# A change to a kernel

A Trainium2 kernel in Tile for eight cores. Each change is traced through the code before it is run; then its result is given, and at the end why.

## The inputs

From the reference program:

~~~python
kernel_name = 'mk_sandwich_d2_jaxref_r8_40702d'
~~~

The reference program's inputs, by name, type and shape, before any split over the cores:

~~~text
L0_attn_hidden_states: bfloat16 [2, 512, 256]
L0_attn_Wq: bfloat16 [256, 2048]
L0_attn_Wk: bfloat16 [256, 2048]
L0_attn_Wv: bfloat16 [256, 2048]
L0_attn_Wo: bfloat16 [2048, 256]
L0_attn_bo: bfloat16 [256]
L0_ffn_router_w: bfloat16 [256, 8]
L0_ffn_gate_w: bfloat16 [8, 256, 256]
L0_ffn_up_w: bfloat16 [8, 256, 256]
L0_ffn_down_w: bfloat16 [8, 256, 256]
L0_ffn_shared_gate_w: bfloat16 [256, 256]
L0_ffn_shared_up_w: bfloat16 [256, 256]
L0_ffn_shared_down_w: bfloat16 [256, 256]
L1_attn_Wqkv: bfloat16 [256, 384]
L1_attn_bqkv: bfloat16 [384]
L1_attn_Wo: bfloat16 [256, 256]
L1_attn_bo: bfloat16 [256]
L1_ffn_router_w: bfloat16 [256, 8]
L1_ffn_gate_w: bfloat16 [8, 256, 256]
L1_ffn_up_w: bfloat16 [8, 256, 256]
L1_ffn_down_w: bfloat16 [8, 256, 256]
L1_ffn_shared_gate_w: bfloat16 [256, 256]
L1_ffn_shared_up_w: bfloat16 [256, 256]
L1_ffn_shared_down_w: bfloat16 [256, 256]
~~~

## The kernel

This version passes the check below.

~~~python
from concourse import mybir
import concourse.bass as bass
from contextlib import ExitStack
F32 = mybir.dt.float32
BF = mybir.dt.bfloat16
FH = mybir.dt.float16
ALU = mybir.AluOpType
ACT = mybir.ActivationFunctionType
ET = mybir.EngineType
G = [list(range(8))]
EPS = 1e-5
KVS = 1.0 / 16.0
def input_shard_spec():
    hs = ("core_b", "hbm")
    return {
        "L0_attn_hidden_states": ("core_a", None, None),
        "L0_attn_Wk": (None, hs),
        "L0_attn_Wv": (None, hs),
    }
def kernel(tc, ins, outs):
    with tc.manual_schedule(engines={ET.PE, ET.Activation, ET.DVE, ET.Pool}):
        body(tc, ins, outs)
def body(tc, ins, outs):
    nc = tc.nc
    V, S, T, P, SY = nc.vector, nc.scalar, nc.tensor, nc.gpsimd, nc.sync
    with ExitStack() as ctx:
        cst = ctx.enter_context(tc.sbuf_pool(name="cst", bufs=1))
        hp_ = ctx.enter_context(tc.sbuf_pool(name="hp", bufs=3))
        def ct(name, shape, dt=FH):
            return cst.tile(shape, dt, name=name)
        pool = {}
        def pt_(name="pa"):
            return pool["p"].tile([128, 512], F32, name=name, tag="r", bufs=pool["n"])
        def keep(name):
            return pool["p"].tile([128, 512], F32, name=name, tag="k" + name, bufs=1)
        x = ins["L0_attn_hidden_states"]
        xb = ct("xb", [128, 4, 256], BF)
        xr = x[0].rearrange("(t p) d -> p t d", p=128)
        SY.dma_start(out=xb[:, 0:2], in_=xr[:, 0:2])
        wkv = ct("wkv", [128, 2, 1024], BF)
        S.dma_start(out=xb[:, 2:4], in_=xr[:, 2:4])
        SY.dma_start(out=wkv[:, :, 0:512], in_=ins["L0_attn_Wk"].rearrange("(k p) n -> p k n", p=128))
        S.dma_start(out=wkv[:, :, 512:1024], in_=ins["L0_attn_Wv"].rearrange("(k p) n -> p k n", p=128))
        wq = ct("wq", [128, 2, 2048], BF)
        SY.dma_start(out=wq[:], in_=ins["L0_attn_Wq"].rearrange("(k p) n -> p k n", p=128))
        wo = ct("wo", [128, 16, 256], BF)
        rwb = ct("rwb", [128, 4, 8], BF)
        for i, L in enumerate(("L0", "L1")):
            SY.dma_start(out=rwb[:, 2 * i:2 * i + 2], in_=ins[L + "_ffn_router_w"].rearrange("(k p) n -> p k n", p=128))
        wqkv = ct("wqkv", [128, 2, 384], BF)
        SY.dma_start(out=wqkv[:], in_=ins["L1_attn_Wqkv"].rearrange("(k p) n -> p k n", p=128))
        SY.dma_start(out=wo[:], in_=ins["L0_attn_Wo"].rearrange("(k p) n -> p k n", p=128))
        brow = ct("brow", [128, 896], BF)
        def load_ffn(L):
            w = {}
            gu = ct(L + "gu", [128, 9, 2, 2, 256], BF)
            dn = ct(L + "dn", [128, 9, 2, 256], BF)
            SY.dma_start(out=gu[:, 8, 0], in_=ins[L + "_ffn_shared_gate_w"].rearrange("(k p) n -> p k n", p=128))
            SY.dma_start(out=gu[:, 8, 1], in_=ins[L + "_ffn_shared_up_w"].rearrange("(k p) n -> p k n", p=128))
            SY.dma_start(out=dn[:, 8], in_=ins[L + "_ffn_shared_down_w"].rearrange("(k p) n -> p k n", p=128))
            for e in range(8):
                for q, nm in ((0, "gate"), (1, "up")):
                    SY.dma_start(out=gu[:, e, q], in_=ins[L + "_ffn_%s_w" % nm][e].rearrange("(k p) n -> p k n", p=128))
                SY.dma_start(out=dn[:, e], in_=ins[L + "_ffn_down_w"][e].rearrange("(k p) n -> p k n", p=128))
            w["gu"], w["dn"] = gu, dn
            return w
        zer = ct("zer", [128, 512], BF)
        V.memset(zer[:], 0.0)
        identf = ct("identf", [128, 128], F32)
        P.memset(identf[:], 0.0)
        P.affine_select(out=identf[:], in_=identf[:], compare_op=ALU.not_equal, fill=1.0, base=0,
                        pattern=[[-1, 128]], channel_multiplier=1)
        junk = ct("junk", [128, 8], F32)
        S.activation(out=junk[:], in_=zer[:, 0:8], func=ACT.Silu)
        mhalf = ct("mhalf", [128, 8], F32)
        V.memset(mhalf[:], -0.5)
        phalf = ct("phalf", [128, 1], F32)
        V.memset(phalf[:], 0.5)
        stt = ct("stt", [128, 13, 2, 6], F32)
        V.memset(stt[:, :, 1, :], 0.0)
        V.memset(stt[:, :, 1, 2:3], 256 * EPS)
        va = ct("va", [128, 4, 4, 2, 65])
        V.memset(va[:, :, :, :, 64:65], 1.0)
        pid_v = V.partition_id()
        ident = ct("ident", [128, 128])
        nident = ct("nident", [128, 128])
        V.tensor_scalar(out=nident[:], in0=identf[:], scalar1=-1.0, scalar2=None, op0=ALU.mult)
        V.tensor_copy(ident[:], identf[:])
        hident = ct("hident", [128, 128])
        P.memset(brow[:], 0.0)
        iota8 = ct("iota8", [128, 8], F32)
        P.iota(iota8[:], pattern=[[1, 8]], base=0, channel_multiplier=0, allow_small_or_imprecise_dtypes=True)
        stA = ExitStack()
        pool["p"] = stA.enter_context(tc.psum_pool(name="psA", bufs=1))
        pool["n"] = 5
        pool["w"] = "w"
        def warm(n, dep=None, cols=512):
            w = pool["p"].tile([128, 512], F32, name="warm", tag=pool["w"], bufs=pool["n"] if pool["w"] == "r" else 1)
            for i in range(n):
                T.matmul(out=w[0:128 if dep is None else dep.shape[1], 0:cols], lhsT=zer[:, 0:128] if dep is None else dep,
                         rhs=zer[:, 0:cols], start=True, stop=True)
        warm(8)
        si = [0]
        def ln_stats(src, nm, pw=True):
            i = si[0]
            si[0] += 1
            V.bn_stats(out=stt[:, i, 0, :], in_=src)
            mv = ct(nm + "mv", [128, 2], F32)
            V.bn_aggr(out=mv[:], in_=stt[:, i])
            rs = ct(nm + "rs", [128, 1], F32)
            P.tensor_tensor(out=rs[:], in0=mv[:, 1:2], in1=mhalf[:, 0:1], op=ALU.pow)
            return mv, rs
        def transp(dst, src_tiles, eng, nm, dt=FH, idn=None):
            pt = pt_("pt" + nm)
            pv = pt[:].bitcast(dt) if dt != F32 else pt[:]
            n = len(src_tiles)
            for i, s_ in enumerate(src_tiles):
                T.transpose(out=pv[:, i * 128:(i + 1) * 128], in_=s_, identity=(idn or ident)[:])
            if eng is S:
                S.copy(out=dst, in_=pv[:, 0:n * 128])
            else:
                V.tensor_copy(dst, pv[:, 0:n * 128])
        own = pid_v % 4
        b4 = (pid_v // 4) * 4
        mvA = ct("mvA", [128, 4, 2], F32)
        rsA = ct("rsA", [128, 4], F32)
        xn = ct("xn", [128, 4, 256])
        xT = ct("xT", [128, 4, 2, 128])
        def bn(t):
            V.bn_stats(out=stt[:, t, 0, :], in_=xb[:, t])
        def agg(t):
            V.bn_aggr(out=mvA[:, t], in_=stt[:, t])
            if t == 0:
                V.tensor_scalar(out=xn[:, t], in0=xb[:, t], scalar1=mvA[:, t, 0:1], scalar2=None, op0=ALU.subtract)
            else:
                S.activation(out=xn[:, t], in_=xb[:, t], func=ACT.Identity, scale=-1.0, bias=mvA[:, t, 0:1])
            if t % 2:
                P.tensor_tensor(out=rsA[:, t - 1:t + 1], in0=mvA[:, t - 1:t + 1, 1], in1=mhalf[:, 0:2], op=ALU.pow)
        si[0] = 4
        bn(0)
        agg(0)
        bn(1)
        bn(2)
        agg(1)
        bn(3)
        agg(2)
        agg(3)
        ka = ct("ka", [128, 4, 512])
        pkk = [keep("pkk0"), keep("pkk1")]
        pool["n"] = 5
        def trA(t):
            pt = pt_("ptA")
            for k in range(2):
                T.matmul(out=pt[:, k * 128:k * 128 + 128], lhsT=xn[:, t, k * 128:k * 128 + 128], rhs=(nident if t else ident)[:], start=True, stop=True)
            dst = xT[:, t].rearrange("p k n -> p (k n)")
            if t in (1, 2):
                V.tensor_copy(dst, pt[:, 0:256])
            else:
                S.copy(out=dst, in_=pt[:, 0:256])
        def kvproj(t):
            pk = pt_("pk")
            pvs = [pt_("pv")] if t < 3 else [pt_("pv"), pt_("pv")]
            n = 512 // len(pvs)
            for dk in range(2):
                T.matmul(out=pk[:], lhsT=xT[:, t, dk], rhs=wkv[:, dk, 0:512], start=dk == 0, stop=dk == 1)
            for i, p in enumerate(pvs):
                for dk in range(2):
                    T.matmul(out=p[:, 0:n], lhsT=xT[:, t, dk], rhs=wkv[:, dk, 512 + i * n:512 + (i + 1) * n], start=dk == 0, stop=dk == 1)
            S.activation(out=ka[:, t], in_=pk[:], func=ACT.Relu, scale=rsA[:, t:t + 1])
            for i, p in enumerate(pvs):
                dst = va[:, t, i * n // 128:(i + 1) * n // 128, :, 0:64]
                src = p[:, 0:n].rearrange("p (h a w) -> p h a w", a=2, w=64)
                if i:
                    S.activation(out=dst, in_=src, func=ACT.Copy, scale=rsA[:, t:t + 1])
                else:
                    V.tensor_scalar(out=dst, in0=src, scalar1=rsA[:, t:t + 1], scalar2=None, op0=ALU.mult)
        def kvmm(t):
            for h in range(4):
                T.matmul(out=pkk[h // 2][:, (h % 2) * 130:(h % 2) * 130 + 130], lhsT=ka[:, t, h * 128:(h + 1) * 128],
                         rhs=va[:, t, h].rearrange("p a w -> p (a w)"),
                         start=(t == 0 and h % 2 == 0), stop=t == 3, skip_group_check=True)
        SY.dma_start(out=brow[0:1, 0:256], in_=ins["L0_attn_bo"].rearrange("(o n) -> o n", o=1))
        SY.dma_start(out=brow[0:1, 256:640], in_=ins["L1_attn_bqkv"].rearrange("(o n) -> o n", o=1))
        SY.dma_start(out=brow[0:1, 640:896], in_=ins["L1_attn_bo"].rearrange("(o n) -> o n", o=1))
        e0 = ct("e0", [128, 128], BF)
        P.memset(e0[:], 0.0)
        P.memset(e0[0:1], 1.0)
        onesm = ct("onesm", [128, 128], F32)
        P.memset(onesm[:], 1.0 / 256)
        wqp = ct("wqp", [128, 2, 2, 4, 128], BF)
        wkp = ct("wkp", [128, 2, 2, 128], BF)
        bqp = ct("bqp", [128, 2, 4, 128], BF)
        bkp = ct("bkp", [128, 2, 128], BF)
        for t_ in (wqp, wkp, bqp, bkp):
            P.memset(t_[:], 0.0)
        rwf = {}
        rw0 = {}
        trA(0)
        trA(1)
        kvproj(0)
        trA(2)
        kvproj(1)
        trA(3)
        kvmm(0)
        kvproj(2)
        kvmm(1)
        kvproj(3)
        kvmm(2)
        xTo = ct("xTo", [128, 256])
        V.tensor_copy(xTo[:], xT[:, bass.ds(own, 1)].rearrange("p s k n -> p (s k n)"))
        kvmm(3)
        pay = ct("pay", [128, 4, 65])
        kvall = ct("kvall", [128, 8, 260])
        for b in range(2):
            for hh in range(2):
                src = pkk[b][64 * hh:64 * hh + 64, 0:260].rearrange("p (h w) -> p h w", w=130)[:, :, 65 * hh:65 * hh + 65]
                dst = pay[64 * hh:64 * hh + 64, 2 * b:2 * b + 2]
                if b == 0:
                    V.tensor_scalar(out=dst, in0=src, scalar1=KVS, scalar2=None, op0=ALU.mult)
                else:
                    S.mul(out=dst, in_=src, mul=KVS)
        with tc.collective(replica_groups=G, shared_outs=[kvall[:]], sems=1) as cc:
            inc = cc.remote_dma_broadcast_einops(kvall[:], pay[:].rearrange("p h w -> p (h w)"),
                                                 remote_sem=cc.sems[0], repeat="R p f -> S p R f")
            cc.wait_inc(cc.sems[0], inc, acquire=[kvall[:]])
        qT = ct("qT", [128, 16, 128])
        for i in range(4):
            pq = pt_("pq")
            for k in range(4):
                c = i * 4 + k
                for dk in range(2):
                    T.matmul(out=pq[:, k * 128:(k + 1) * 128], lhsT=wq[:, dk, c * 128:(c + 1) * 128],
                             rhs=xTo[:, dk * 128:dk * 128 + 128], start=dk == 0, stop=dk == 1)
            dst = qT[:, 4 * i:4 * i + 4].rearrange("p a b -> p (a b)")
            if i % 2:
                V.tensor_scalar(out=dst, in0=pq[:], scalar1=0.0, scalar2=None, op0=ALU.max)
            else:
                S.activation(out=dst, in_=pq[:], func=ACT.Relu)
        xo = ct("xo", [128, 256], BF)
        V.tensor_copy(xo[:], xb[:, bass.ds(own, 1)].rearrange("p s n -> p (s n)"))
        clipA = ct("clipA", [128, 1], F32)
        V.tensor_copy(clipA[:], mvA[:, bass.ds(own, 1), 1:2].rearrange("p s n -> p (s n)"))
        P.tensor_tensor(out=clipA[:], in0=clipA[:], in1=phalf[:], op=ALU.pow)
        P.tensor_scalar(out=clipA[:], in0=clipA[:], scalar1=1e-6 * KVS, scalar2=None, op0=ALU.mult)
        V.tensor_scalar(out=hident[:], in0=identf[:], scalar1=0.5, scalar2=None, op0=ALU.mult)
        for i, L in enumerate(("L0", "L1")):
            rw0[L] = ct(L + "rw0", [128, 2, 8], F32)
            V.tensor_copy(rw0[L][:], rwb[:, 2 * i:2 * i + 2])
        for dk in range(2):
            for v in range(2):
                P.tensor_copy(wqp[:, dk, v].rearrange("p r (j d) -> p r j d", d=32)[:, :, :, 0:8],
                              wqkv[:, dk, 0:256].rearrange("p (j v r d) -> p v r j d", v=2, r=4, d=8)[:, v])
                P.tensor_copy(wkp[:, dk, v].rearrange("p (j d) -> p j d", d=32)[:, :, 0:8],
                              wqkv[:, dk, 256:320].rearrange("p (j v d) -> p v j d", v=2, d=8)[:, v])
        for v in range(2):
            P.tensor_copy(bqp[0:1, v].rearrange("p r (j d) -> p r j d", d=32)[:, :, :, 0:8],
                          brow[0:1, 256:512].rearrange("p (j v r d) -> p v r j d", v=2, r=4, d=8)[:, v])
            P.tensor_copy(bkp[0:1, v].rearrange("p (j d) -> p j d", d=32)[:, :, 0:8],
                          brow[0:1, 512:576].rearrange("p (j v d) -> p v j d", v=2, d=8)[:, v])
        W0 = load_ffn("L0")
        wo1 = ct("wo1", [128, 2, 256], BF)
        SY.dma_start(out=wo1[:], in_=ins["L1_attn_Wo"].rearrange("(k p) n -> p k n", p=128))
        W1 = load_ffn("L1")
        warm(3)
        kvs = ct("kvs", [128, 16, 65])
        V.tensor_copy(kvs[:].rearrange("p h w -> p (h w)"), kvall[:, bass.ds(b4, 4)].rearrange("p s f -> p (s f)"))
        pn = [pt_("pn0"), pt_("pn1")]
        for c in range(16):
            for hh in range(2):
                sl = slice(64 * hh, 64 * hh + 64)
                T.matmul(out=pn[hh][:, c:c + 1], lhsT=qT[sl, c], rhs=kvs[sl, c, 64:65], start=True, stop=True)
        nrm = ct("nrm", [128, 2, 16], F32)
        for hh in range(2):
            V.tensor_scalar(out=nrm[:, hh], in0=pn[hh][:, 0:16], scalar1=clipA[:], scalar2=None, op0=ALU.max)
        V.reciprocal(nrm[:], nrm[:])
        on = ct("on", [128, 16, 2, 64])
        oT = ct("oT", [128, 16, 128])
        pool["n"] = 5
        pos = {}
        for q2 in range(2):
            pos[q2] = [pt_("po"), pt_("po")]
            for i in range(8):
                c = q2 * 8 + i
                for hh in range(2):
                    sl = slice(64 * hh, 64 * hh + 64)
                    T.matmul(out=pos[q2][hh][:, i * 64:(i + 1) * 64], lhsT=qT[sl, c], rhs=kvs[sl, c, 0:64], start=True, stop=True)
            for hh in range(2):
                if q2 == 1 and hh == 1:
                    for i in range(8):
                        S.activation(out=on[:, 8 + i, 1], in_=pos[1][1][:, i * 64:(i + 1) * 64], func=ACT.Copy, scale=nrm[:, 1, 8 + i:9 + i])
                    continue
                V.tensor_tensor(out=on[:, q2 * 8:q2 * 8 + 8, hh],
                                in0=pos[q2][hh][:].rearrange("p (h w) -> p h w", w=64),
                                in1=nrm[:, hh, q2 * 8:q2 * 8 + 8].unsqueeze(2).to_broadcast([128, 8, 64]), op=ALU.mult)
        warm(3)
        pr = pt_("pr")
        for i, L in enumerate(("L0", "L1")):
            for dk in range(2):
                T.matmul(out=pr[:, 8 * i:8 * i + 8], lhsT=onesm[:], rhs=rw0[L][:, dk], start=dk == 0, stop=dk == 1)
        pw = keep("pkk0")
        T.matmul(out=pw[:, 0:256], lhsT=e0[:], rhs=brow[:, 0:256], start=True, stop=False)
        for c8 in range(2):
            for h_ in range(2):
                pt = pt_("ptO")
                pv = pt[:, 0:256].bitcast(FH)
                for i in range(4):
                    T.transpose(out=pv[:, i * 128:(i + 1) * 128], in_=on[:, c8 * 8 + h_ * 4 + i].rearrange("p a b -> p (a b)"), identity=ident[:])
                dst = oT[:, c8 * 8 + h_ * 4:c8 * 8 + h_ * 4 + 4].rearrange("p a b -> p (a b)")
                if c8 == h_:
                    V.tensor_copy(dst, pv)
                else:
                    S.copy(out=dst, in_=pv)
        for c in range(16):
            T.matmul(out=pw[:, 0:256], lhsT=oT[:, c], rhs=wo[:, c], start=False, stop=c == 15)
        for i, L in enumerate(("L0", "L1")):
            rwf[L] = ct(L + "rwf", [128, 2, 8], F32)
            V.tensor_tensor(out=rwf[L][:], in0=rw0[L][:], in1=pr[:, 8 * i:8 * i + 8].unsqueeze(1).to_broadcast([128, 2, 8]),
                            op=ALU.subtract)
        bq8 = ct("bq8", [128, 2, 4], F32)
        bk2 = ct("bk2", [128, 2], F32)
        bv = ct("bv", [128, 64], F32)
        def gut(q):
            return pool["p"].tile([128, 512], F32, name="gu%d" % q, tag="gu%d" % q, bufs=3 - q)
        def bias_mm():
            pbq = gut(0)
            for v in range(2):
                for r in range(4):
                    T.matmul(out=pbq[:, v * 4 + r:v * 4 + r + 1], lhsT=bqp[:, v, r], rhs=e0[:, 0:1], start=True, stop=True)
                T.matmul(out=pbq[:, 8 + v:9 + v], lhsT=bkp[:, v], rhs=e0[:, 0:1], start=True, stop=True)
            T.matmul(out=pbq[:, 16:80], lhsT=e0[:], rhs=brow[:, 576:640], start=True, stop=True)
            return pbq
        def bias_copy(pbq):
            V.tensor_copy(bq8[:].rearrange("p v r -> p (v r)"), pbq[:, 0:8])
            V.tensor_copy(bk2[:], pbq[:, 8:10])
            V.tensor_copy(bv[:], pbq[:, 16:80])
        def residual(pw_ap, xprev, nm):
            mv, rs = ln_stats(pw_ap, nm)
            xa = ct(nm + "xa", [128, 256], F32)
            V.scalar_tensor_tensor(out=xa[:], in0=pw_ap, scalar=rs[:], in1=xprev, op0=ALU.mult, op1=ALU.add)
            xnew = ct(nm + "x", [128, 256], F32)
            def exact():
                nm_ = ct(nm + "nm", [128, 1], F32)
                P.tensor_tensor(out=nm_[:], in0=mv[:, 0:1], in1=rs[:], op=ALU.mult)
                P.tensor_scalar(out=xnew[:], in0=xa[:], scalar1=nm_[:], scalar2=None, op0=ALU.subtract)
            return xa, xnew, exact
        def moe(xin, exact, W, L, last=False):
            py = keep("py")
            xTf = ct(L + "xTf", [128, 2, 128], F32)
            transp(xTf[:].rearrange("p k n -> p (k n)"), [xin[:, 0:128], xin[:, 128:256]], S, L + "f", F32, identf)
            pl = pt_("pl")
            for dk in range(2):
                T.matmul(out=pl[:, 0:8], lhsT=xTf[:, dk], rhs=rwf[L][:, dk], start=dk == 0, stop=dk == 1)
            mv, rs = ln_stats(xin[:], L + "m")
            exact()
            xnh = ct(L + "xnh", [128, 256])
            V.tensor_scalar(out=xnh[:], in0=xin[:], scalar1=mv[:, 0:1], scalar2=None, op0=ALU.subtract)
            if L == "L0":
                pbq = bias_mm()
                warm(1)
            else:
                warm(2)
            hrs = ct(L + "hrs", [128, 1], F32)
            V.tensor_scalar(out=hrs[:], in0=rs[:], scalar1=0.5, scalar2=None, op0=ALU.mult)
            th8 = ct(L + "th8", [128, 8], F32)
            S.activation(out=th8[:], in_=pl[:, 0:8], func=ACT.Tanh, scale=hrs[:])
            m8 = ct(L + "m8", [128, 8], F32)
            dr = ct(L + "dr", [128, 128])
            V.tensor_scalar(out=dr[:], in0=ident[:], scalar1=rs[:], scalar2=None, op0=ALU.mult)
            pxb = gut(1)
            for dk in range(2):
                T.matmul(out=pxb[:, dk * 128:dk * 128 + 128], lhsT=xnh[:, dk * 128:dk * 128 + 128], rhs=dr[:], start=True, stop=True)
            xTb = ct(L + "xTb", [128, 2, 128])
            S.copy(out=xTb[:].rearrange("p k n -> p (k n)"), in_=pxb[:, 0:256])
            th = ct(L + "th", [128, 8], F32)
            V.max(out=th[:], in_=th8[:])
            dsc = ct(L + "dsc", [128, 128])
            V.scalar_tensor_tensor(out=dsc[:], in0=dr[:], scalar=th[:, 0:1], in1=dr[:], op0=ALU.mult, op1=ALU.add)
            V.max(out=m8[:], in_=pl[:, 0:8])
            pxs = gut(1)
            for dk in range(2):
                T.matmul(out=pxs[:, dk * 128:dk * 128 + 128], lhsT=xnh[:, dk * 128:dk * 128 + 128], rhs=dsc[:], start=True, stop=True)
            xsT = ct(L + "xsT", [128, 2, 128])
            ix = ct(L + "ix", [128, 8], mybir.dt.uint32)
            V.max_index(out=ix[:], in_max=m8[:], in_values=pl[:, 0:8])
            V.tensor_copy(xsT[:].rearrange("p k n -> p (k n)"), pxs[:, 0:256])
            ixf = ct(L + "ixf", [128, 1], F32)
            V.tensor_copy(ixf[:], ix[:, 0:1])
            mask = ct(L + "mask", [128, 8])
            V.tensor_scalar(out=mask[:], in0=iota8[:], scalar1=ixf[:], scalar2=None, op0=ALU.is_equal)
            M = ct(L + "M", [128, 8, 128])
            first = [True]
            pg = {}
            def gu(e, q):
                xt = xTb if e == 8 else xsT
                pg[e, q] = gut(q)
                for f in range(2):
                    for dk in range(2):
                        T.matmul(out=pg[e, q][:, f * 128:f * 128 + 128],
                                 lhsT=W["gu"][:, e, q, dk, f * 128:f * 128 + 128],
                                 rhs=xt[:, dk], start=dk == 0, stop=dk == 1)
            def silu(e):
                sg = hp_.tile([128, 2, 128], FH, name="sg", tag="sg")
                S.activation(out=sg[:].rearrange("p f t -> p (f t)"), in_=pg[e, 0][:, 0:256], func=ACT.Silu, scale=1.0 if e == 8 else 0.5)
                return sg
            def msk(e, sg):
                sm = hp_.tile([128, 2, 128], FH, name="sm", tag="sm")
                V.tensor_tensor(out=sm[:], in0=sg[:], in1=M[:, e].unsqueeze(1).to_broadcast([128, 2, 128]), op=ALU.mult)
                return sm
            def hid(e, sm):
                h = hp_.tile([128, 2, 128], FH, name="h", tag="h")
                if e == 7:
                    for f in range(2):
                        V.tensor_tensor(out=h[:, f], in0=pg[e, 1][:, f * 128:f * 128 + 128], in1=sm[:, f], op=ALU.mult)
                else:
                    V.tensor_tensor(out=h[:].rearrange("p f t -> p (f t)"), in0=pg[e, 1][:, 0:256],
                                    in1=sm[:].rearrange("p f t -> p (f t)"), op=ALU.mult)
                return h
            def down(e, hm):
                for f in range(2):
                    T.matmul(out=py[:, 0:256], lhsT=hm[:, f], rhs=W["dn"][:, e, f], start=first[0], stop=(e == 7 and f == 1))
                    first[0] = False
            def masks(i):
                pm = pt_("pm")
                for e in range(4):
                    T.matmul(out=pm[:, e * 128:e * 128 + 128], lhsT=mask[:, i * 4 + e:i * 4 + e + 1].to_broadcast([128, 128]),
                             rhs=hident[:], start=True, stop=True)
                return pm
            def mcopy(i, pm):
                S.copy(out=M[:, i * 4:i * 4 + 4].rearrange("p e t -> p (e t)"), in_=pm[:])
            gu(8, 0)
            gu(8, 1)
            if L == "L0":
                bias_copy(pbq)
            gu(0, 0)
            gu(0, 1)
            sg8 = silu(8)
            pm0 = masks(0)
            hm8 = hid(8, sg8)
            mcopy(0, pm0)
            gu(1, 0)
            gu(1, 1)
            sg = silu(0)
            sm = {0: msk(0, sg)}
            down(8, hm8)
            gu(2, 0)
            sg = silu(1)
            pm1 = masks(1)
            mcopy(1, pm1)
            hm = hid(0, sm[0])
            sm[1] = msk(1, sg)
            sg = silu(2)
            for e in range(8):
                if e < 6:
                    gu(e + 2, 1)
                if e < 5:
                    gu(e + 3, 0)
                hn = hid(e + 1, sm[e + 1]) if e < 7 else None
                if e < 6:
                    sm[e + 2] = msk(e + 2, sg)
                if e < 5:
                    sg = silu(e + 3)
                down(e, hm)
                hm = hn
            if not last:
                S.activation(out=junk[:], in_=sg[:, 0, 0:8], func=ACT.Exp)
                warm(12)
            return py[:, 0:256]
        x1a, x1, ex1 = residual(pw[:, 0:256], xo[:], "r0")
        warm(6)
        stA.close()
        stM = ExitStack()
        pool["p"] = stM.enter_context(tc.psum_pool(name="psM", bufs=1))
        pool["n"] = 2
        pool["w"] = "r"
        pyo = moe(x1a, ex1, W0, "L0")
        x2a, x2, ex2 = residual(pyo, x1[:], "r1")
        mv, rs = ln_stats(x2a[:], "c")
        ex2()
        stM.close()
        stC = ExitStack()
        psC = stC.enter_context(tc.psum_pool(name="psC", bufs=1))
        pool["w"] = "w"
        pool["p"] = psC
        def psc2(name):
            return psC.tile([128, 1024], F32, name=name, tag="psc", bufs=3)
        xc = ct("xc", [128, 256])
        V.tensor_scalar(out=xc[:], in0=x2a[:], scalar1=mv[:, 0:1], scalar2=None, op0=ALU.subtract)
        drc = ct("drc", [128, 128])
        V.tensor_scalar(out=drc[:], in0=ident[:], scalar1=rs[:], scalar2=None, op0=ALU.mult)
        xcT = ct("xcT", [128, 2, 128])
        pxc = psc2("pxc")
        for dk in range(2):
            T.matmul(out=pxc[:, dk * 128:dk * 128 + 128], lhsT=xc[:, dk * 128:dk * 128 + 128], rhs=drc[:], start=True, stop=True)
        V.tensor_copy(xcT[:].rearrange("p k n -> p (k n)"), pxc[:, 0:256])
        kvp = ct("kvp", [128, 320])
        qc = ct("qc", [128, 2, 4, 128])
        def qproj(v, tiles):
            for r2 in range(2):
                for r in range(2):
                    for dk in range(2):
                        T.matmul(out=tiles[r2][:, r * 128:r * 128 + 128], lhsT=wqp[:, dk, v, 2 * r2 + r], rhs=xcT[:, dk],
                                 start=dk == 0, stop=dk == 1)
                V.tensor_tensor(out=qc[:, v, 2 * r2:2 * r2 + 2], in0=tiles[r2].rearrange("p (r t) -> p r t", r=2),
                                in1=bq8[:, v, 2 * r2:2 * r2 + 2].unsqueeze(2).to_broadcast([128, 2, 128]), op=ALU.add)
        pk2 = psc2("pk2")
        pk3 = psc2("pk3")
        def qtiles():
            return [psC.tile([128, 512], F32, name="qt" + t, tag=t, bufs=1)[:, 0:256] for t in ("av", "w")]
        qproj(0, qtiles())
        for v in range(2):
            for dk in range(2):
                T.matmul(out=(pk3 if v else pk2)[:, 0:128], lhsT=wkp[:, dk, v], rhs=xcT[:, dk], start=dk == 0, stop=dk == 1)
            S.activation(out=kvp[:, v * 128:v * 128 + 128], in_=(pk3 if v else pk2)[:, 0:128], func=ACT.Identity, bias=bk2[:, v:v + 1])
        for dk in range(2):
            T.matmul(out=pk2[:, 512:576], lhsT=xcT[:, dk], rhs=wqkv[:, dk, 320:384], start=dk == 0, stop=dk == 1)
        V.tensor_tensor(out=kvp[:, 256:320], in0=pk2[:, 512:576], in1=bv[:], op=ALU.add)
        kva = ct("kva", [128, 8, 320])
        with tc.collective(replica_groups=G, shared_outs=[kva[:]], sems=1) as cc:
            inc = cc.remote_dma_broadcast_einops(kva[:], kvp[:], remote_sem=cc.sems[0], repeat="R p f -> S p R f")
            cc.wait_inc(cc.sems[0], inc, acquire=[kva[:]])
        v9 = ct("v9", [128, 4, 8, 9])
        kc = ct("kc", [128, 4, 2, 128])
        SCL = 1.0 / (8.0 ** 0.5)
        units = [(kt, v, jp) for kt in range(4) for v in range(2) for jp in range(2)]
        def scores(u):
            kt, v, jp = units[u]
            psc = psC.tile([128, 1024], F32, name="psc", tag="psc", bufs=3)
            for i in range(2):
                j = jp * 2 + i
                kk = kvp[32 * j:32 * j + 8, v * 128:v * 128 + 128] if kt == 0 else kc[32 * j:32 * j + 8, kt, v]
                T.matmul(out=psc[:, i * 512:i * 512 + 512], lhsT=kk,
                         rhs=qc[32 * j:32 * j + 8, v].rearrange("p r t -> p (r t)"), start=True, stop=True)
            return psc
        def av_mm(u, pe):
            kt, v, jp = units[u]
            for i in range(2):
                g = (jp * 2 + i) * 2 + v
                for r in range(4):
                    h = 4 * g + r
                    T.matmul(out=av[:, h * 9:h * 9 + 9], lhsT=pe[:, i, r * 128:r * 128 + 128], rhs=v9[:, kt, g],
                             start=(u == 0 and i == 0 and r == 0), stop=kt == 3, skip_group_check=True)
        pend = [scores(0), scores(1)]
        qproj(1, qtiles())
        V.memset(v9[:, :, :, 8:9], 1.0)
        V.tensor_copy(v9[:, 0, :, 0:8], kvp[:, 256:320].rearrange("p (g d) -> p g d", d=8))
        for i in range(1, 4):
            sl = bass.ds(b4 + (own + i) % 4, 1)
            V.tensor_copy(kc[:, i].rearrange("p v t -> p (v t)"), kva[:, sl, 0:256].rearrange("p s f -> p (s f)"))
            V.tensor_copy(v9[:, i, :, 0:8], kva[:, sl, 256:320].rearrange("p s (g d) -> p (s g) d", d=8))
        pend.append(scores(2))
        av = psC.tile([128, 512], F32, name="av", tag="av", bufs=1)
        for u in range(16):
            psc = pend.pop(0)
            pe = hp_.tile([128, 2, 512], BF, name="pe", tag="pe")
            S.activation(out=pe[:].rearrange("p a b -> p (a b)"), in_=psc[:], func=ACT.Exp, scale=SCL)
            if u + 3 < 16:
                pend.append(scores(u + 3))
            if u in (11, 12, 13):
                warm(2)
            if u == 14:
                warm(1)
            av_mm(u, pe)
        warm(2)
        S.activation(out=junk[:], in_=pe[:, 0, 0:8], func=ACT.Silu)
        stC.close()
        stD = ctx.enter_context(ExitStack())
        rd = ct("rd", [128, 32], F32)
        a3 = av[:, 0:288].rearrange("p (h w) -> p h w", w=9)
        V.reciprocal(rd[:], a3[:, :, 8])
        oc = ct("oc", [128, 32, 8])
        V.tensor_tensor(out=oc[:], in0=a3[:, :, 0:8], in1=rd[:].unsqueeze(2).to_broadcast([128, 32, 8]), op=ALU.mult)
        pool["p"] = stD.enter_context(tc.psum_pool(name="psD", bufs=1))
        pool["w"] = "r"
        ocT = ct("ocT", [128, 2, 128])
        ocf = oc[:].rearrange("p h d -> p (h d)")
        pw2 = pt_("pw2")
        T.matmul(out=pw2[:, 0:256], lhsT=e0[:], rhs=brow[:, 640:896], start=True, stop=False)
        transp(ocT[:].rearrange("p k n -> p (k n)"), [ocf[:, 0:128], ocf[:, 128:256]], V, "oc")
        for k in range(2):
            T.matmul(out=pw2[:, 0:256], lhsT=ocT[:, k], rhs=wo1[:, k], start=False, stop=k == 1)
        x3a, x3, ex3 = residual(pw2[:, 0:256], x2[:], "r2")
        warm(4)
        pyo = moe(x3a, ex3, W1, "L1", last=True)
        mv, rs = ln_stats(pyo, "fin")
        y = ct("finy", [128, 256], F32)
        V.tensor_scalar(out=y[:], in0=pyo, scalar1=mv[:, 0:1], scalar2=None, op0=ALU.subtract)
        fin = ct("fin", [128, 256], BF)
        V.scalar_tensor_tensor(out=fin[:], in0=y[:], scalar=rs[:], in1=x3[:], op0=ALU.mult, op1=ALU.add)
        fall = ct("fall", [128, 8, 256], BF)
        ov = outs[0][:].rearrange("b (t p) d -> p (b t) d", p=128)
        with tc.collective(replica_groups=G, shared_outs=[fall[:]], sems=4) as cc:
            for i in range(4):
                sl = slice(32 * i, 32 * i + 32)
                inc = cc.remote_dma_broadcast_einops(fall[sl], fin[sl], remote_sem=cc.sems[i], repeat="R p f -> S p R f")
            for i, q in enumerate((SY, S, SY, S)):
                sl = slice(32 * i, 32 * i + 32)
                cc.wait_inc(cc.sems[i], inc, acquire=[fall[sl]])
                q.dma_start(out=ov[sl], in_=fall[sl])
~~~

## The check

Each version is built for the chip and then run in the instruction-level simulator with its race detector on. The run must end, and the outputs must be finite and agree with the reference within bounds. A version can fail by a data race, a semaphore race, a deadlock, NaN or inf, wrong values, a read of memory that it has not written, or a refusal by the build. The simulator fills memory that was never written with NaN and refuses most reads of bytes that still belong to an earlier tile. Tile gives a tile its slot at its first write; tiles of one tag take their slots in the order in which the code first writes them, while other ready work may be reordered; a deadlock over slots is found when the kernel is built.

## Change 1, to the kernel above

~~~diff
--- before.py
+++ after.py
@@ -10,6 +10,7 @@
 G = [list(range(8))]
 EPS = 1e-5
 KVS = 1.0 / 16.0
+GU = (4, 6, 8, 10, 11, 12)
 def input_shard_spec():
     hs = ("core_b", "hbm")
     return {
@@ -76,6 +77,12 @@
         V.memset(mhalf[:], -0.5)
         phalf = ct("phalf", [128, 1], F32)
         V.memset(phalf[:], 0.5)
+        blk4 = ct("blk4", [128, 4], BF)
+        V.memset(blk4[:], 0.0)
+        for j in range(4):
+            V.memset(blk4[32 * j:32 * j + 32, j:j + 1], 1.0)
+        one4 = ct("one4", [4, 1], BF)
+        V.memset(one4[:], 1.0)
         stt = ct("stt", [128, 13, 2, 6], F32)
         V.memset(stt[:, :, 1, :], 0.0)
         V.memset(stt[:, :, 1, 2:3], 256 * EPS)
@@ -531,14 +538,86 @@
                 T.matmul(out=psc[:, i * 512:i * 512 + 512], lhsT=kk,
                          rhs=qc[32 * j:32 * j + 8, v].rearrange("p r t -> p (r t)"), start=True, stop=True)
             return psc
-        def av_mm(u, pe):
-            kt, v, jp = units[u]
+        def av_mm(unit, pe, first=False):
+            kt, v, jp = unit
             for i in range(2):
                 g = (jp * 2 + i) * 2 + v
                 for r in range(4):
                     h = 4 * g + r
                     T.matmul(out=av[:, h * 9:h * 9 + 9], lhsT=pe[:, i, r * 128:r * 128 + 128], rhs=v9[:, kt, g],
-                             start=(u == 0 and i == 0 and r == 0), stop=kt == 3, skip_group_check=True)
+                             start=first and i == 0 and r == 0, stop=kt == 3, skip_group_check=True)
+        sqq = ct("sqq", [128, 2, 512], BF)
+        sqk = ct("sqk", [128, 1024], BF)
+        mx = ct("mx", [4, 4], F32)
+        sf = ct("sf", [4, 1], BF)
+        fl = ct("fl", [1, 1], mybir.dt.int32)
+        def norm2(i, src):
+            pn2 = psC.tile([128, 512], F32, name="pn2", tag="w", bufs=1)
+            T.matmul(out=pn2[0:4, :], lhsT=blk4[:], rhs=src, start=True, stop=True)
+            V.tensor_reduce(out=mx[:, i:i + 1], in_=pn2[0:4, :], axis=mybir.AxisListType.X, op=ALU.max)
+        def guard(step):
+            if step == 0:
+                for v in range(2):
+                    f = qc[:, v].rearrange("p r t -> p (r t)")
+                    V.tensor_tensor(out=sqq[:, v], in0=f, in1=f, op=ALU.mult)
+                V.tensor_tensor(out=sqk[:, 0:256], in0=kvp[:, 0:256], in1=kvp[:, 0:256], op=ALU.mult)
+                f = kc[:, 1:4].rearrange("p k v t -> p (k v t)")
+                V.tensor_tensor(out=sqk[:, 256:1024], in0=f, in1=f, op=ALU.mult)
+            elif step <= 2:
+                norm2(step - 1, sqq[:, step - 1])
+            elif step <= 4:
+                norm2(step - 1, sqk[:, (step - 3) * 512:(step - 2) * 512])
+            elif step == 5:
+                m2 = ct("m2", [4, 2], F32)
+                for i in range(2):
+                    V.tensor_reduce(out=m2[:, i:i + 1], in_=mx[:, 2 * i:2 * i + 2], axis=mybir.AxisListType.X, op=ALU.max)
+                mp = ct("mp", [4, 1], F32)
+                V.tensor_tensor(out=mp[:], in0=m2[:, 0:1], in1=m2[:, 1:2], op=ALU.mult)
+                V.tensor_scalar(out=sf[:], in0=mp[:], scalar1=60.0 * 60.0 * 8.0, scalar2=None, op0=ALU.is_le)
+                pf = psC.tile([128, 512], F32, name="pf", tag="w", bufs=1)
+                T.matmul(out=pf[0:1, 0:1], lhsT=sf[:], rhs=one4[:], start=True, stop=True)
+                V.tensor_scalar(out=fl[:], in0=pf[0:1, 0:1], scalar1=3.5, scalar2=None, op0=ALU.is_lt)
+        def shifted():
+            m32 = ct("m32", [128, 32], F32)
+            def kk(kt, j, v):
+                return kvp[32 * j:32 * j + 8, v * 128:v * 128 + 128] if kt == 0 else kc[32 * j:32 * j + 8, kt, v]
+            for h in range(32):
+                g, r = h // 4, h % 4
+                j, v = g // 2, g % 2
+                psm = psC.tile([128, 1024], F32, name="psm", tag="psc", bufs=3)
+                for kt in range(4):
+                    T.matmul(out=psm[:, kt * 128:kt * 128 + 128], lhsT=qc[32 * j:32 * j + 8, v, r], rhs=kk(kt, j, v),
+                             start=True, stop=True)
+                V.tensor_reduce(out=m32[:, h:h + 1], in_=psm[:, 0:512], axis=mybir.AxisListType.X, op=ALU.max)
+            mh = ct("mh", [128, 32], BF)
+            ml = ct("ml", [128, 32], F32)
+            V.tensor_copy(mh[:], m32[:])
+            V.tensor_tensor(out=ml[:], in0=m32[:], in1=mh[:], op=ALU.subtract)
+            mhf = ct("mhf", [128, 32], F32)
+            V.tensor_copy(mhf[:], mh[:])
+            nones = ct("nones", [128, 128], BF)
+            V.memset(nones[:], -1.0)
+            dg = ct("dg", [128, 2, 8, 128], BF)
+            for v in range(2):
+                for jp in range(2):
+                    for i in range(2):
+                        for r in range(4):
+                            h = 4 * ((jp * 2 + i) * 2 + v) + r
+                            for p, src in enumerate((mhf, ml)):
+                                V.tensor_scalar(out=dg[:, p, i * 4 + r], in0=identf[:], scalar1=src[:, h:h + 1], scalar2=None, op0=ALU.mult)
+                    for kt in range(4):
+                        psc = psC.tile([128, 1024], F32, name="psc", tag="psc", bufs=3)
+                        for i in range(2):
+                            j = jp * 2 + i
+                            o = psc[:, i * 512:i * 512 + 512]
+                            T.matmul(out=o, lhsT=kk(kt, j, v), rhs=qc[32 * j:32 * j + 8, v].rearrange("p r t -> p (r t)"),
+                                     start=True, stop=False)
+                            for p in range(2):
+                                T.matmul(out=o, lhsT=nones[:], rhs=dg[:, p, i * 4:i * 4 + 4].rearrange("p r t -> p (r t)"),
+                                         start=False, stop=p == 1)
+                        pe = hp_.tile([128, 2, 512], BF, name="pe", tag="pe")
+                        S.activation(out=pe[:].rearrange("p a b -> p (a b)"), in_=psc[:], func=ACT.Exp, scale=SCL)
+                        av_mm((kt, v, jp), pe, first=(v == 0 and jp == 0 and kt == 0))
         pend = [scores(0), scores(1)]
         qproj(1, qtiles())
         V.memset(v9[:, :, :, 8:9], 1.0)
@@ -555,11 +634,18 @@
             S.activation(out=pe[:].rearrange("p a b -> p (a b)"), in_=psc[:], func=ACT.Exp, scale=SCL)
             if u + 3 < 16:
                 pend.append(scores(u + 3))
-            if u in (11, 12, 13):
+            if u in GU:
+                guard(GU.index(u))
+            if u in (12, 13):
                 warm(2)
             if u == 14:
                 warm(1)
-            av_mm(u, pe)
+            av_mm(units[u], pe, first=u == 0)
+        idx = {ET.PE: T.value_load(fl[:], min_val=0, max_val=1), ET.Activation: S.value_load(fl[:], min_val=0, max_val=1),
+               ET.DVE: V.value_load(fl[:], min_val=0, max_val=1)}
+        for arm in tc.Switch(idx, 2):
+            if arm:
+                shifted()
         warm(2)
         S.activation(out=junk[:], in_=pe[:, 0, 0:8], func=ACT.Silu)
         stC.close()
~~~

### Trace

1. The diff, hunk by hunk.
 - `GU = (4, 6, 8, 10, 11, 12)`: a module constant.
 - `blk4` [128,4] BF and `one4` [4,1] BF: new SBUF constants, memset on DVE.
 - `av_mm(unit, pe, first=False)`: takes a tuple, and `start` now comes from `first`.
 - `sqq`, `sqk`, `mx`, `sf`, `fl`: new SBUF tiles. `norm2` uses a PSUM tile `pn2` of tag "w" (bufs=1).
 - `guard(step)`: squares on DVE, four matmul and max pairs, then a flag `fl` (int32) through `pf`, also tag "w".
 - `shifted()`: a second softmax with tag "psc" tiles, tag "pe" tiles, `dg`, `nones`, `m32` and others.
 - Loop: `guard(GU.index(u))`; `warm(2)` dropped at u=11; `av_mm(units[u], pe, first=u == 0)`.
 - After the loop: three `value_load`s and `tc.Switch(idx, 2)`, with `shifted()` in arm 1.

2. `av_mm`. The old start was `u == 0 and i == 0 and r == 0`; the new one is `first and i == 0 and r == 0` with `first=u == 0`. For u=0 one matmul of eight clears the bank. For u=7 and u=15 none does. `unit` is `units[u]`, so kt, v and jp are unchanged. The main path computes what it did.

3. Do `blk4` and `one4` hold data before use? `V.memset(blk4[:], 0.0)` fills all, and four memsets at partitions 0, 32, 64, 96 set column j to 1. They precede the loop by far, and Tile orders PE behind DVE. Two-byte elements at two-byte offsets in SBUF are element-aligned.

4. guard(0) at u=4. It reads `qc[:, v]` for v=0 and 1. `qproj(0, ...)` wrote v=0, and `qproj(1, qtiles())`, before the loop, wrote v=1 over r2=0,1, so all four r. `kvp[:, 0:256]` was written by the two Identity activations. `kc[:, 1:4]` was written by the copies for i=1..3; `kc[:, 0]` is never written, and the slice leaves it out. The flattened width is 3*2*128 = 768, which matches `sqk[:, 256:1024]`. Both inputs of each multiply start at partition 0, so no quadrant mismatch exists.

5. Do rows 8 to 31 of each 32-row block spoil the norm? `wqp`, `wkp`, `bqp` and `bkp` are memset to zero and filled only in `[..., 0:8]` of each 32, so those rows of qc and kvp are zero plus a zero bias. The block sum is the norm of 8 values.

6. norm2 trips. Step 1 (u=6) handles `sqq[:, 0]` into mx column 0; step 2 (u=8) `sqq[:, 1]` into column 1; step 3 (u=10) `sqk[:, 0:512]` into column 2; step 4 (u=11) `sqk[:, 512:1024]` into column 3. Each matmul has K=128, M=4, N=512, exactly one 2 KiB bank. DVE reduces `pn2[0:4, :]`, the rows that were written. All of mx is written before step 5.

7. PSUM budget of psC: tag psc is 3 tiles of 4 KiB (6 banks), av one, w one: 8. `pn2` and `pf` join tag "w" at the same 512 fp32 size, so nothing grows.

8. Can the single "w" slot lock up? First-write order is the qproj(0) tile, the qproj(1) tile, pn2 four times, pf, then warm at 12, 13, 14 and after the Switch. Each pn2 is freed by a DVE reduce that waits only on its own matmul. At u=12 PE issues pf's matmul, which waits on `sf`; DVE reaches `sf` after the fourth reduce, whose matmul PE issued at u=11. Then `fl` reads pf, and warm's matmul waits for that read. DVE never waits on anything PE issues later. No cycle. Slot reuse is also what orders a PE write after a DVE read in that bank, so a collision is excluded.

9. Step 5 arithmetic. m2 holds the max of columns 0–1 and of 2–3; mp is their product; sf is 1 where mp ≤ 28800. pf is the sum of four flags by `lhsT=sf[:]` [4,1] and `rhs=one4[:]` [4,1], giving a [1,1] output. `is_lt` 3.5 yields 0 or 1, so `fl` fits `min_val=0, max_val=1`. A PSUM read of fp32 by DVE with int32 output to SBUF is legal. The bound means |score|*SCL ≤ 60, so exp stays finite.

10. Switch. The dictionary covers PE, Activation and DVE; `shifted` uses exactly T, S and V, no Pool and no DMA. `value_load` reads `fl` after its writer through Tile's tracking. The bodies of `tc.Switch` and `value_load` are not printed, so nothing is claimed about their internals.

11. The arm must build even if it is not taken. psm tiles: four N=128 matmuls fill columns 0:512, then a reduce reads them. Tag psc has no live holder: `pend` is empty after u=15. Tiles `mh`, `ml`, `mhf`, `nones` and `dg` are all written before their reads; `dg` is rewritten per (v, jp), with Tile ordering the write after the earlier matmuls.

12. Is there a lock on tag "pe"? The outer `pe` of u=15 is read after the Switch by `S.activation(out=junk[:], in_=pe[:, 0, 0:8], ...)`, so one of three slots stays held through the arm, while `shifted` first-writes 16 more. Slots come from a free pool: u=13 and u=14 are released, the first two arm tiles take them, and the third takes the first arm tile's slot after its av_mm. Two slots circulate; only a strict rotation would stick.

13. Arm values. `nones` times diag(m) gives -m[q] on every key row; mh plus ml restores m to well under fp32 score error. The first group member has `start=True`, the next two do not. It has K=8 in row group j, followed by K=128 matmuls in the same bank; the Trainium skill's PSUM page names different row tiles of one tiling mode as the hazard, and the full-height matmul also uses row group j, so the pair cannot run side by side as two disjoint tiles. `first` holds only at v=jp=kt=0, which clears av afresh. Either arm therefore yields a correct softmax.

14. SBUF growth: sqq 2048, sqk 2048, dg 4096, small tiles under 1 KiB; the large weights and activations leave tens of KiB. No sum is needed. The names do not collide with existing ones.

15. Weighing. No race, unwritten read or value error was found. On modest LayerNorm-scaled q and k the flag should be 0, leaving the old results. The riskiest new access is the arm's reuse of tag "pe" under a live outer `pe`; two free slots close it. Residual risk lies in Switch being accepted by the build. A pass is expected.

Verdict before the run: it passes the check (chance of passing: 75 in 100).

### Result

The version deadlocked.

~~~text
concourse.bass_interp.DeadlockException: Deadlock detected!
Tile pe_1411 (needed by I-1185, BassTileSwitchBlock from kernel.py::646) is waiting for a slot of tag 'pe' (without tag= or offset=, a tile's tag is its name) of pool 'hp' (bufs=3); only 1 of that tag's slots is held (by pe_1148), but this control-flow block can't start until as many are free as its body uses.
If the tiles on a line above must be live at the same time, raise bufs= for their tag or give some of them another tag.
Core 0, ins I-1725, InstMatmult from kernel.py::107 deadlocked waiting for instruction I-1185, BassTileSwitchBlock from kernel.py::646 to start in instruction I-1725
Core 0, ins I-1726, InstMatmult from kernel.py::107 deadlocked waiting for instruction I-1725, InstMatmult from kernel.py::107 to start in instruction I-1726
Core 0, ins I-1727, InstActivation from kernel.py::650 deadlocked waiting for instruction I-1185, BassTileSwitchBlock from kernel.py::646 to start in instruction I-1727
Core 0, ins I-1728, BassTilePoolBoundary (release boundary of pool psC) from kernel.py::651 deadlocked waiting for instruction I-1627, InstMatmult from kernel.py::613 to complete in instruction I-1728
Core 0, ins I-1728, BassTilePoolBoundary (release boundary of pool psC) from kernel.py::651 deadlocked waiting for instruction I-1602, InstMatmult from kernel.py::547 to complete in instruction I-1728
Core 0, ins I-1728, BassTilePoolBoundary (release boundary of pool psC) from kernel.py::651 deadlocked waiting for instruction I-1300, InstTensorReduce from kernel.py::591 to complete in instruction I-1728
Core 0, ins I-1728, BassTilePoolBoundary (release boundary of pool psC) from kernel.py::651 deadlocked waiting for instruction I-1577, InstMatmult from kernel.py::616 to complete in instruction I-1728
Core 0, ins I-1728, BassTilePoolBoundary (release boundary of pool psC) from kernel.py::651 deadlocked waiting for instruction I-1275, InstMatmult from kernel.py::589 to complete in instruction I-1728
[cut]
~~~

## Trying a fix

The message says that the `BassTileSwitchBlock` from kernel.py::646 cannot start: `pe_1411` needs tag 'pe' of pool 'hp' (bufs=3), one slot is held by `pe_1148`, and the block needs as many free as its body uses. `shifted()` writes 16 tiles of that tag, so its body evidently uses all three; two are free. `pe_1148` is the tile of u=15. Its last reader, `S.activation(out=junk[:], in_=pe[:, 0, 0:8], func=ACT.Silu)`, stands after the Switch, matching the wait of I-1727. That reader waits for the block, and the block for its slot. The new Switch set this off; step 12 counted circulation, not the entry condition. A repair must end the tile's life before the Switch. The result in `junk` is never read, so `zer` serves equally and costs no SBUF. The printed message is cut.

~~~diff
--- before.py
+++ after.py
@@ -648,5 +648,5 @@
                 shifted()
         warm(2)
-        S.activation(out=junk[:], in_=pe[:, 0, 0:8], func=ACT.Silu)
+        S.activation(out=junk[:], in_=zer[:, 0:8], func=ACT.Silu)
         stC.close()
         stD = ctx.enter_context(ExitStack())
~~~

After the edit the u=15 tile is last read by its `av_mm`, before the Switch, so all three 'pe' slots can be free on entry. Tag 'psc' also has three, and `pend` is empty by then. The Silu call keeps its place and reads a constant written at the start, so no space or value changes. What remains is a second fault that the build never reached: the three `value_load` registers, the arm's code, or the detector's view of the join. Chance of passing: 80 in 100.

The patched version passed the check.

The pass confirms that the late read of `pe` held the slot and that one changed operand cures the fault; the patched version was not run on a chip. The Silu call gives up only its data dependency on the u=15 tile and keeps its place behind the Switch, and all of change 1 stays. The run does not show which arm was taken, so the values of `shifted()` remain unproven. The try says that a repair must end the tile's life before the Switch; that is too strict, because the message itself also offers a larger `bufs=` or another tag. No other place needs mending.

## Why change 1 failed

The deciding rule is the message's own: a control-flow block starts only when as many slots of a tag are free as its body uses, so a tile written before the block and read after it, where `manual_schedule` keeps that reader behind the block as here, takes one away for the whole block. Before change 1 the same activation stood after the loop with no block in front of it, so nothing blocked the release.

On a chip. The build stops while the instructions are being ordered, so no program exists and nothing reaches a chip.

On a chip. The build stops while the instructions are being ordered, so no program exists and nothing reaches a chip.

The trace in hindsight. Step 12 found the right tag and the right live tile and then closed the question wrongly: "Two slots circulate; only a strict rotation would stick." It counted only how tiles inside the arm take slots one by one, as ordinary loop tiles do, and not the entry condition.

Step 10 had declined to claim anything about the internals of `tc.Switch`, yet step 12 relied on such a claim, and step 15 repeated it as "two free slots close it". The printed code showed the risk: bufs=3 for `hp`, 16 first writes of "pe" in the arm, and a read of the outer `pe` after the join.

Step 13's claim that the K=8 and K=128 matmuls "cannot run side by side" is an inference from the row group that they share, and no run here tests it. The failing version never ran the arm, and the pass of the patched version does not show that it was taken.

Step 13 is also wrong that mh plus ml restores m "to well under fp32 score error". `dg` is BF, so the low part is rounded to bf16 as well and the sum falls short of fp32 precision. This does no harm, since the same shift is subtracted for every key of a query and cancels in the division.

To carry over. When a Switch arm allocates tiles of a pool tag, check that the tiles of that tag written before the block and read after it, where `manual_schedule` keeps those readers behind the block, leave enough slots free, because by the message the block starts only when as many slots are free as its body uses.
